# A change to a kernel

A Trainium2 kernel in Tile for eight cores. Each change is traced through the code before it is run; then its result is given, and at the end why.

## The inputs

From the reference program:

~~~python
kernel_name = 'mk_flamingo_gated_d1_seqx_r4_180e52'
~~~

The reference program's inputs, by name, type and shape, before any split over the cores:

~~~text
x: bfloat16 [8, 512, 256]
ctx_768: bfloat16 [8, 512, 192]
g_xattn: bfloat16 [1]
g_ffn: bfloat16 [1]
L0_xattn_Wq: bfloat16 [256, 256]
L0_xattn_Wk: bfloat16 [256, 192]
L0_xattn_Wv: bfloat16 [256, 192]
L0_xattn_Wo: bfloat16 [256, 256]
L0_xattn_bo: bfloat16 [256]
L0_ffn_router_ln_scale: bfloat16 [256]
L0_ffn_router_ln_bias: bfloat16 [256]
L0_ffn_router_w: bfloat16 [8, 256]
L0_ffn_router_b: bfloat16 [8]
L0_ffn_expert_ln_scale: bfloat16 [8, 256]
L0_ffn_expert_ln_bias: bfloat16 [8, 256]
L0_ffn_w1: bfloat16 [8, 1024, 256]
L0_ffn_b1: bfloat16 [8, 1024]
L0_ffn_w2: bfloat16 [8, 256, 1024]
L0_ffn_b2: bfloat16 [8, 256]
~~~

## The kernel

This version passes the check below.

~~~python
import contextlib
import concourse.bass as bass
import concourse.tile as tile
from concourse import mybir
from concourse.libnrt import PhysicalAddress, logical_to_physical_core_id
from concourse.replica_groups import get_dma_mask_from_physical
ACT = mybir.ActivationFunctionType
ALU = mybir.AluOpType
AX = mybir.AxisListType
BF = mybir.dt.bfloat16
F16 = mybir.dt.float16
F32 = mybir.dt.float32
I32 = mybir.dt.int32
U32 = mybir.dt.uint32
ENG = mybir.EngineType
PSUM = bass.MemoryType.PSUM
GROUPS = [list(range(8))]
S8 = ("core_a", "core_b", "hbm")
def input_shard_spec():
    return {
        "x": (S8, None, None),
        "ctx_768": (S8, None, None),
        "L0_ffn_expert_ln_scale": (S8, None),
        "L0_ffn_expert_ln_bias": (S8, None),
        "L0_ffn_w1": (S8, None, None),
        "L0_ffn_b1": (S8, None),
        "L0_ffn_w2": (S8, None, None),
        "L0_ffn_b2": (S8, None),
    }
def kernel(tc, ins, outs):
    nc = tc.nc
    out = outs[0][:]
    ins = {k: a[:] for k, a in ins.items()}
    v, g, s, pe, sp = nc.vector, nc.gpsimd, nc.scalar, nc.tensor, nc.sync
    with (
        tc.tile_pool(name="const", bufs=1) as cp,
        tc.tile_pool(name="work", bufs=1) as wp,
        tc.tile_pool(name="wt", bufs=1) as wtp,
    ):
        x_sb = cp.tile([128, 4, 256], BF, name="x_sb")
        ctx_sb = cp.tile([128, 4, 192], BF, name="ctx_sb")
        wq_sb = cp.tile([128, 2, 256], BF, name="wq_sb")
        wk_sb = cp.tile([128, 2, 192], BF, name="wk_sb")
        wv_sb = cp.tile([128, 2, 192], BF, name="wv_sb")
        wo_sb = cp.tile([128, 2, 256], BF, name="wo_sb")
        w1_sb = cp.tile([128, 8, 256], BF, name="w1_sb")
        w2_sb = cp.tile([128, 2, 1024], BF, name="w2_sb")
        ident = cp.tile([128, 128], BF, name="ident")
        nident = cp.tile([128, 128], BF, name="nident")
        tri = cp.tile([128, 128], BF, name="tri")
        ones = cp.tile([128, 128], BF, name="ones")
        zz = cp.tile([128, 512], BF, name="zz")
        mhalf = cp.tile([128, 4], F32, name="mhalf")
        vec = cp.tile([14, 128], BF, name="vec")
        vecr = cp.tile([6, 128], BF, name="vecr")
        g2 = cp.tile([128, 2], BF, name="g2")
        bo_sb = cp.tile([1, 256], BF, name="bo_sb")
        rw_sb = cp.tile([8, 256], BF, name="rw_sb")
        rb_bc = cp.tile([128, 8], BF, name="rb_bc")
        iota = cp.tile([128, 1025], F16, name="iota")
        iota32 = cp.tile([128, 1025], I32, name="iota32")
        ap = tc.alloc_tile_pool(name="attn", bufs=1)
        vaug = ap.tile([128, 4, 4, 65], BF, name="vaug")
        kT = [ap.tile([128, 512], BF, name=f"kT{p}") for p in range(2)]
        qT = [ap.tile([128, 512], BF, name=f"qT{h}") for h in range(4)]
        mine1 = wtp.tile([128, 2062], BF, name="mine1")
        mine2 = wtp.tile([128, 2048], BF, name="mine2")
        wall1 = wtp.tile([128, 8, 2062], BF, name="wall1")
        wall2 = wtp.tile([128, 8, 2048], BF, name="wall2")
        yes = [wp.tile([128, 2, 512], BF, name=f"ye{j}") for j in range(2)]
        rec = [nc.dram_tensor(f"slot_records{j}", [1024, 2], F32)[:] for j in range(8)]
        manual = contextlib.ExitStack()
        manual.enter_context(tc.manual_schedule(engines={ENG.PE, ENG.Activation, ENG.DVE, ENG.Pool, ENG.SP}))
        sp.dma_start(x_sb[:], ins["x"][0].rearrange("(p i) d -> p i d", i=4))
        s.dma_start(ctx_sb[:], ins["ctx_768"][0].rearrange("(p i) d -> p i d", i=4))
        sp.dma_start(wk_sb[:], ins["L0_xattn_Wk"].rearrange("(e p) d -> p e d", p=128))
        s.dma_start(wq_sb[:], ins["L0_xattn_Wq"].rearrange("(e p) d -> p e d", p=128))
        sp.dma_start(w1_sb[:], ins["L0_ffn_w1"][0].rearrange("(t p) d -> p t d", p=128))
        s.dma_start(wv_sb[:], ins["L0_xattn_Wv"].rearrange("(e p) d -> p e d", p=128))
        sp.dma_start(w2_sb[:], ins["L0_ffn_w2"][0].rearrange("(t p) h -> p t h", p=128))
        sp.dma_start(g2[:, 0:1], ins["g_xattn"].unsqueeze(0).to_broadcast([128, 1]))
        sp.dma_start(g2[:, 1:2], ins["g_ffn"].unsqueeze(0).to_broadcast([128, 1]))
        sp.dma_start(bo_sb[:], ins["L0_xattn_bo"].unsqueeze(0))
        sp.dma_start(wo_sb[:], ins["L0_xattn_Wo"].rearrange("(e p) d -> p e d", p=128))
        sp.dma_start(rw_sb[:], ins["L0_ffn_router_w"])
        sp.dma_start(rb_bc[:], ins["L0_ffn_router_b"].unsqueeze(0).to_broadcast([128, 8]))
        v.memset(zz[:], 0.0)
        for t in rec:
            sp.dma_start(t.rearrange("(q s) w -> q (s w)", q=16), zz[0:16, 0:256].bitcast(F32))
        v.memset(ident[:], 0.0)
        g.affine_select(out=ident[:], in_=ident[:], compare_op=ALU.not_equal, fill=1.0, base=0, pattern=[[-1, 128]], channel_multiplier=1)
        for off, n, src in (
            (0, 8, ins["L0_ffn_b1"][0]),
            (8, 2, ins["L0_ffn_expert_ln_scale"][0]),
            (10, 2, ins["L0_ffn_expert_ln_bias"][0]),
            (12, 2, ins["L0_ffn_b2"][0]),
        ):
            g.dma_start(vec[off : off + n, :], src.rearrange("(r c) -> r c", c=128))
        v.memset(mhalf[:], -0.5)
        for h in range(4):
            o = 64 - h % 2 * 64
            v.memset(qT[h][o : o + 64, :], 0.0)
        class Norm:
            def __init__(self, src, eps, one_plus, name):
                self.src, self.eps, self.op = src, eps, one_plus
                self.st = wp.tile([128, 4, 6], F32, name=name + "_st")
                self.mv = wp.tile([128, 4, 2], F32, name=name + "_mv")
                self.ve = wp.tile([128, 4], F32, name=name + "_ve")
                self.rs = wp.tile([128, 4], F32, name=name + "_rs")
                self.mr = wp.tile([128, 4], F32, name=name + "_mr")
            def stats(self, j):
                p = slice(2 * j, 2 * j + 2)
                for i in (2 * j, 2 * j + 1):
                    v.bn_stats(out=self.st[:, i, :], in_=self.src(i))
                for i in (2 * j, 2 * j + 1):
                    v.bn_aggr(out=self.mv[:, i, :], in_=self.st[:, i, :])
                v.tensor_scalar(out=self.ve[:, p], in0=self.mv[:, p, 1], scalar1=self.op, scalar2=self.eps, op0=ALU.mult, op1=ALU.add)
                g.tensor_tensor(out=self.rs[:, p], in0=self.ve[:, p], in1=mhalf[:, p], op=ALU.pow)
        with (
            tc.tile_pool(name="ps_x1", bufs=2, space=PSUM) as ps_x1,
            tc.tile_pool(name="ps_b", bufs=3, space=PSUM) as ps_b,
            tc.tile_pool(name="ps_c", bufs=3, space=PSUM) as ps_c,
        ):
            def B():
                return ps_b.tile([128, 512], F32, name="pb")
            def C():
                return ps_c.tile([128, 512], F32, name="pc")
            def as_bf(t):
                return t[:].bitcast(BF)
            def transpose_pair(src, dst, j, alloc=C):
                t = as_bf(alloc())
                for k in range(2):
                    for i in range(2):
                        pe.transpose(t[:, k * 256 + i * 128 : k * 256 + (i + 1) * 128], src[:, 2 * j + i, k * 128 : (k + 1) * 128], ident[:])
                v.tensor_copy(dst[:, :, j * 256 : (j + 1) * 256], t[:, 0:512].rearrange("p (k t) -> p k t", k=2))
            def sq_weight(src, name, copy, alloc=C):
                w = ap.tile([128, 2, 256], BF, name=name)
                t = as_bf(alloc())
                for k in range(2):
                    for e in range(2):
                        pe.transpose(t[:, (k * 2 + e) * 128 : (k * 2 + e + 1) * 128], src[:, e, k * 128 : (k + 1) * 128], ident[:])
                copy(w[:].rearrange("p k e -> p (k e)"), t[:, 0:512])
                return w
            def kv_weight(src, name, copy):
                w = ap.tile([96, 2, 256], BF, name=name)
                t = as_bf(C())
                for k in range(2):
                    for e in range(2):
                        pe.transpose(t[0:96, (k * 2 + e) * 128 : (k * 2 + e + 1) * 128], src[:, e, k * 96 : (k + 1) * 96], ident[:])
                copy(w[:].rearrange("p k e -> p (k e)"), t[0:96, 0:512])
                return w
            def warm(n, t):
                for _ in range(n):
                    pe.matmul(t[:], lhsT=zz[:, 0:128], rhs=zz[:], start=True, stop=True)
            def own_w1(k, copy):
                t = as_bf(C())
                for h in range(8):
                    pe.transpose(t[:, h * 128 : (h + 1) * 128], w1_sb[:, h, k * 128 : (k + 1) * 128], ident[:])
                copy(mine1[:, k * 1024 : (k + 1) * 1024], t)
            def pair_mm(p, wT, xT, alloc):
                m = alloc()
                for k in range(2):
                    pe.matmul(m[:], lhsT=wT[:, k, p * 128 : (p + 1) * 128], rhs=xT[:, k, :], start=k == 0, stop=k == 1)
                return m
            def head_copy(copy, dst, m, h):
                o = h % 2 * 64
                copy(dst[h][o : o + 64, :], m[o : o + 64, :])
            early = B()
            warm(4, early)
            x1 = wp.tile([128, 4, 256], F32, name="x1")
            xp1 = [ps_x1.tile([128, 512], F32, name="px") for _ in range(2)]
            for j in range(2):
                pe.matmul(xp1[j][:], lhsT=ident[:], rhs=x_sb[:, 2 * j : 2 * j + 2, :], start=True, stop=True)
            xn = ap.tile([128, 4, 256], BF, name="xn")
            n1 = Norm(lambda i: x_sb[:, i, :], 1e-5, 1.0, "ln1")
            n1.stats(0)
            n1.stats(1)
            for off, src in ((0, ins["L0_ffn_router_ln_scale"]), (2, ins["L0_ffn_router_ln_bias"]), (4, ins["L0_xattn_bo"])):
                g.dma_start(vecr[off : off + 2, :], src.rearrange("(r c) -> r c", c=128))
            cT = ap.tile([96, 2, 512], BF, name="cT")
            t = as_bf(C())
            for k in range(2):
                for i in range(4):
                    pe.transpose(t[0:96, k * 512 + i * 128 : k * 512 + (i + 1) * 128], ctx_sb[:, i, k * 96 : (k + 1) * 96], ident[:])
            for k in range(2):
                s.copy(cT[:, k, :], t[0:96, k * 512 : (k + 1) * 512])
            wkT = kv_weight(wk_sb, "wkT", s.copy)
            wqT = sq_weight(wq_sb, "wqT", s.copy, B)
            for i in range(4):
                v.tensor_scalar(out=xn[:, i, :], in0=x_sb[:, i, :], scalar1=n1.mv[:, i, 0:1], scalar2=n1.rs[:, i : i + 1], op0=ALU.subtract, op1=ALU.mult)
            xT = ap.tile([128, 2, 512], BF, name="xT")
            transpose_pair(xn, xT, 0)
            transpose_pair(xn, xT, 1)
            tokid = cp.tile([128, 4], I32, name="tokid")
            bot = ap.tile([128, 256], BF, name="bot")
            coll = contextlib.ExitStack()
            cc = coll.enter_context(tc.collective(replica_groups=GROUPS, shared_outs=[wall1[:], wall2[:]], sems=2))
            tg = cp.tile([128, 2], F32, name="tg")
            on = ap.tile([128, 4, 4, 64], BF, name="on")
            onv = on[:].rearrange("p i h d -> p i (h d)")
            oT = ap.tile([128, 2, 512], BF, name="oT")
            pT = [ap.tile([128, 4, 512], BF, name=f"pT{h}") for h in range(4)]
            rs = wp.tile([128, 4, 4], F32, name="rs")
            def probs(h, kt):
                sc = B()
                pe.matmul(sc[:], lhsT=kT[h // 2][:, kt * 128 : (kt + 1) * 128], rhs=qT[h][:], start=True, stop=True)
                s.activation(pT[h][:, kt, :], sc[:], ACT.Exp, scale=0.125)
            def probs_half(h, kt, j):
                sc = B()
                for u in range(2):
                    pe.matmul(sc[:, u * 256 : (u + 1) * 256], lhsT=kT[h // 2][:, (kt + u) * 128 : (kt + u + 1) * 128], rhs=qT[h][:, j * 256 : (j + 1) * 256], start=True, stop=True)
                s.activation(pT[h][:, kt : kt + 2, j * 256 : (j + 1) * 256], sc[:].rearrange("p (u t) -> p u t", u=2), ACT.Exp, scale=0.125)
            os = {}
            def values(h, lo=0, hi=4, alloc=C):
                o = os[h, lo] = alloc()
                for i in range(lo, hi):
                    for kt in range(4):
                        pe.matmul(o[:, i * 65 : (i + 1) * 65], lhsT=pT[h][:, kt, i * 128 : (i + 1) * 128], rhs=vaug[:, kt, h, :], start=kt == 0, stop=kt == 3)
            def normalise(h, lo=0, hi=4):
                n = hi - lo
                ov = os[h, lo][:, lo * 65 : hi * 65].rearrange("p (i d) -> p i d", i=n)
                v.reciprocal(rs[:, h, lo:hi], ov[:, :, 64])
                v.scalar_tensor_tensor(out=on[:, lo:hi, h, :], in0=ov[:, :, 0:64], scalar=tg[:, 0:1], in1=rs[:, h, lo:hi].unsqueeze(2).to_broadcast([128, n, 64]), op0=ALU.mult, op1=ALU.mult)
            def heads_to_rows(k, lo=0, hi=4):
                t = as_bf(C())
                for i in range(lo, hi):
                    pe.transpose(t[:, i * 128 : (i + 1) * 128], onv[:, i, k * 128 : (k + 1) * 128], ident[:])
                v.tensor_copy(oT[:, k, lo * 128 : hi * 128], t[:, lo * 128 : hi * 128])
            def own_w2(hh, copy):
                t = as_bf(C())
                for h in range(4):
                    for k in range(2):
                        pe.transpose(t[:, (h * 2 + k) * 128 : (h * 2 + k + 1) * 128], w2_sb[:, k, (hh * 4 + h) * 128 : (hh * 4 + h + 1) * 128], ident[:])
                copy(mine2[:, hh * 1024 : (hh + 1) * 1024], t)
            def project_v(i):
                m = C()
                for j in range(2):
                    for k in range(2):
                        pe.matmul(m[:, j * 256 : (j + 1) * 256], lhsT=cT[:, k, (i + j) * 128 : (i + j + 1) * 128], rhs=wvT[:, k, :], start=k == 0, stop=k == 1)
                v.tensor_copy(vaug[:, i : i + 2, :, 0:64], m[:].rearrange("p (j h d) -> p j h d", j=2, h=4))
            def x1_of(i):
                return xp1[i // 2][:, (i % 2) * 256 : (i % 2 + 1) * 256]
            def project_bias():
                for j in range(2):
                    pe.matmul(xp1[j][:], lhsT=ones[:], rhs=bot[:].unsqueeze(1).to_broadcast([128, 2, 256]), start=False, stop=True, skip_group_check=True)
            def project_o(k, j):
                for i in (2 * j, 2 * j + 1):
                    pe.matmul(x1_of(i), lhsT=oT[:, k, i * 128 : (i + 1) * 128], rhs=woT[:, k, :], start=False, stop=True, skip_group_check=True)
            def router_bias():
                for k in range(2):
                    pe.matmul(lps[0][:, 0:32].rearrange("p (i e) -> p i e", i=4), lhsT=bob[:, k : k + 1].to_broadcast([128, 128]), rhs=rwc[:, k : k + 1, :].to_broadcast([128, 4, 8]), start=k == 0, stop=True, skip_group_check=True)
            def router_o(k, j):
                for i in (2 * j, 2 * j + 1):
                    pe.matmul(lps[0][:, i * 8 : (i + 1) * 8], lhsT=oT[:, k, i * 128 : (i + 1) * 128], rhs=wor[:, k, :], start=False, stop=True, skip_group_check=True)
            mk = [pair_mm(0, wkT, cT, B)]
            s.copy(kT[0][:], mk[0][:])
            mq = [pair_mm(0, wqT, xT, B)]
            head_copy(s.copy, qT, mq[0], 0)
            own_w1(0, v.tensor_copy)
            head_copy(v.tensor_copy, qT, mq[0], 1)
            probs(0, 0)
            own_w1(1, v.tensor_copy)
            t = as_bf(C())
            pe.transpose(t[:, 0:14], vec[:], ident[0:14, 0:14])
            v.tensor_copy(mine1[:, 2048:2062], t[:, 0:14])
            i1 = cc.remote_dma_broadcast_einops(wall1[:], mine1[:], remote_sem=cc.sems[0], repeat="R p f -> S p R f")
            g.memset(vaug[:, :, :, 64], 1.0)
            probs(0, 1)
            mk.append(pair_mm(1, wkT, cT, C))
            v.tensor_copy(kT[1][:], mk[1][:])
            probs(0, 2)
            mq.append(pair_mm(1, wqT, xT, C))
            head_copy(v.tensor_copy, qT, mq[1], 2)
            probs(0, 3)
            own_w2(0, v.tensor_copy)
            s.activation(tg[:], g2[:], ACT.Tanh)
            probs(1, 0)
            wvT = kv_weight(wv_sb, "wvT", v.tensor_copy)
            head_copy(s.copy, qT, mq[1], 3)
            probs(1, 1)
            own_w2(1, s.copy)
            i2 = cc.remote_dma_broadcast_einops(wall2[:], mine2[:], remote_sem=cc.sems[1], repeat="R p f -> S p R f")
            v.memset(ones[:], 1.0)
            v.memset(tri[:], 0.0)
            g.affine_select(out=tri[:], in_=tri[:], compare_op=ALU.is_ge, fill=1.0, base=0, pattern=[[-1, 128]], channel_multiplier=1)
            probs(1, 2)
            project_v(0)
            probs(1, 3)
            project_v(2)
            rps = as_bf(C())
            for k in range(2):
                pe.transpose(rps[:, k * 8 : (k + 1) * 8], rw_sb[:, k * 128 : (k + 1) * 128], ident[0:8, 0:8])
            pe.transpose(rps[:, 16:22], vecr[:], ident[0:6, 0:6])
            rv = cp.tile([128, 22], F32, name="rv")
            rwm = cp.tile([128, 2, 8], F32, name="rwm")
            rvb = cp.tile([128, 22], BF, name="rvb")
            rwb = cp.tile([128, 2, 8], BF, name="rwb")
            bob = cp.tile([128, 2], BF, name="bob")
            std1 = wp.tile([128, 4], F32, name="std1")
            v.tensor_copy(rv[:], rps[:, 0:22])
            for k in range(2):
                g.tensor_scalar(out=rwm[:, k, :], in0=rv[:, k * 8 : (k + 1) * 8], scalar1=rv[:, 16 + k : 17 + k], scalar2=None, op0=ALU.mult)
            g.tensor_copy(rwb[:], rwm[:])
            g.tensor_copy(rvb[:], rv[:])
            g.tensor_scalar(out=bob[:], in0=rv[:, 20:22], scalar1=tg[:, 0:1], scalar2=None, op0=ALU.mult)
            g.tensor_tensor(out=std1[:], in0=n1.ve[:], in1=n1.rs[:], op=ALU.mult)
            g.memset(bot[:], 0.0)
            g.tensor_scalar(out=bot[0:1, :], in0=bo_sb[:], scalar1=tg[0:1, 0:1], scalar2=None, op0=ALU.mult)
            g.iota(iota32[:], pattern=[[1, 1025]], base=0, channel_multiplier=0)
            g.tensor_copy(iota[:], iota32[:])
            g.iota(tokid[:], pattern=[[128, 4]], base=0, channel_multiplier=1)
            for a in yes:
                g.memset(a[:], 0.0)
            probs(2, 0)
            probs(2, 1)
            values(0)
            normalise(0)
            woT = sq_weight(wo_sb, "woT", v.tensor_copy)
            probs(2, 2)
            values(1)
            normalise(1)
            probs(2, 3)
            rwc = cp.tile([128, 2, 8], BF, name="rwc")
            wor = cp.tile([128, 2, 8], BF, name="wor")
            rb = cp.tile([128, 8], F32, name="rb")
            lgx = wp.tile([128, 4, 8], F32, name="lgx")
            rmp = C()
            for k in range(2):
                pe.matmul(rmp[:, 0:8], lhsT=ones[:], rhs=rwb[:, k, :], start=k == 0, stop=k == 1)
            for k in range(2):
                pe.matmul(rmp[:, 8:16], lhsT=rvb[:, 18 + k : 19 + k].to_broadcast([128, 128]), rhs=rvb[:, k * 8 : (k + 1) * 8], start=k == 0, stop=k == 1)
            v.scalar_tensor_tensor(out=rwc[:], in0=rmp[:, 0:8].unsqueeze(1).to_broadcast([128, 2, 8]), scalar=-1.0 / 256, in1=rwm[:], op0=ALU.mult, op1=ALU.add)
            v.tensor_tensor(out=rb[:], in0=rmp[:, 8:16], in1=rb_bc[:], op=ALU.add)
            probs_half(3, 0, 0)
            heads_to_rows(0)
            probs_half(3, 2, 0)
            wop = C()
            for k in range(2):
                for c in range(2):
                    pe.matmul(wop[:, k * 8 : (k + 1) * 8], lhsT=wo_sb[:, c, k * 128 : (k + 1) * 128], rhs=rwc[:, c, :], start=c == 0, stop=c == 1)
            for i in range(4):
                for k in range(2):
                    pe.matmul(wop[:, 16 + i * 8 : 24 + i * 8], lhsT=xT[:, k, i * 128 : (i + 1) * 128], rhs=rwc[:, k, :], start=k == 0, stop=k == 1)
            v.tensor_copy(wor[:].rearrange("p k e -> p (k e)"), wop[:, 0:16])
            v.tensor_tensor(out=lgx[:], in0=wop[:, 16:48].rearrange("p (i e) -> p i e", i=4), in1=std1[:].unsqueeze(2).to_broadcast([128, 4, 8]), op=ALU.mult)
            probs_half(3, 0, 1)
            values(2)
            normalise(2)
            probs_half(3, 2, 1)
            wtmp = wp.tile([128, 1], F32, name="wtmp")
            s.activation(wtmp[:], pT[3][:, 3, 511:512], ACT.Gelu)
            lps = [B()]
            values(3, 0, 2, B)
            normalise(3, 0, 2)
            project_bias()
            values(3, 2, 4, B)
            normalise(3, 2, 4)
            for j in range(2):
                project_o(0, j)
            heads_to_rows(1, 0, 2)
            heads_to_rows(1, 2, 4)
            router_bias()
            for j in range(2):
                router_o(0, j)
            for j in range(2):
                project_o(1, j)
            for j in range(2):
                router_o(1, j)
            idle = B()
            warm(6, idle)
            z = wp.tile([128, 4, 256], BF, name="z")
            n2 = Norm(x1_of, 1e-5 * 1e-6, 1.0 + 1e-6, "ln2")
            raw = wp.tile([128, 4, 8], F32, name="raw")
            lg = wp.tile([128, 4, 8], F32, name="lg")
            m8 = wp.tile([128, 4, 8], F32, name="m8")
            ix = wp.tile([128, 4, 8], U32, name="ix")
            ixf = wp.tile([128, 4, 2], F32, name="ixf")
            eq = wp.tile([128, 2, 4, 8], BF, name="eq")
            mask = wp.tile([128, 4, 8], BF, name="mask")
            dl = wp.tile([128, 4], F32, name="dl")
            th = wp.tile([128, 4], F32, name="th")
            ci = wp.tile([1, 16], I32, name="ci")
            good = wp.tile([1, 1], I32, name="good")
            cnt = wp.tile([128, 8], F32, name="cnt")
            base = wp.tile([128, 9], F32, name="base")
            q1 = wp.tile([128, 4, 8], F32, name="q1")
            pos = wp.tile([128, 4, 8], F32, name="pos")
            ok = wp.tile([128, 16], F32, name="ok")
            okb = wp.tile([128, 16], BF, name="okb")
            okm = wp.tile([128, 1], BF, name="okm")
            def apply(j):
                p = slice(2 * j, 2 * j + 2)
                v.scalar_tensor_tensor(out=n2.mr[:, p], in0=n2.mv[:, p, 0], scalar=-1.0, in1=n2.rs[:, p], op0=ALU.mult, op1=ALU.mult)
                for i in (2 * j, 2 * j + 1):
                    s.activation(z[:, i, :], x1_of(i), ACT.Identity, scale=n2.rs[:, i : i + 1], bias=n2.mr[:, i : i + 1])
            def logits(j):
                p = slice(2 * j, 2 * j + 2)
                v.tensor_tensor(out=raw[:, p, :], in0=lps[0][:, j * 16 : j * 16 + 16].rearrange("p (i e) -> p i e", i=2), in1=lgx[:, p, :], op=ALU.add)
            def top2(j):
                p, tiles = slice(2 * j, 2 * j + 2), (2 * j, 2 * j + 1)
                for i in tiles:
                    v.scalar_tensor_tensor(out=lg[:, i, :], in0=raw[:, i, :], scalar=n2.rs[:, i : i + 1], in1=rb[:], op0=ALU.mult, op1=ALU.add)
                for i in tiles:
                    v.max(m8[:, i, :], lg[:, i, :])
                for i in tiles:
                    v.max_index(ix[:, i, :], m8[:, i, :], lg[:, i, :])
                v.tensor_copy(ixf[:, p, :], ix[:, p, 0:2])
                for r in range(2):
                    v.tensor_tensor(out=eq[:, r, p], in0=iota[:, 0:8].unsqueeze(1).to_broadcast([128, 2, 8]), in1=ixf[:, p, r : r + 1].to_broadcast([128, 2, 8]), op=ALU.is_equal)
                v.tensor_tensor(out=mask[:, p, :], in0=eq[:, 0, p], in1=eq[:, 1, p], op=ALU.add)
            def keep_x1():
                for j in range(2):
                    s.copy(x1[:, 2 * j : 2 * j + 2, :].rearrange("p i d -> p (i d)"), xp1[j][:])
            def counts():
                cps = C()
                pps = C()
                for i in range(4):
                    pe.matmul(cps[:, 0:8], lhsT=ones[:], rhs=mask[:, i, :], start=i == 0, stop=i == 3)
                pe.matmul(pps[:, 0:32], lhsT=tri[:], rhs=mask[:].rearrange("p i e -> p (i e)"), start=True, stop=True)
                for i in range(3):
                    n = 3 - i
                    pe.matmul(pps[:, (i + 1) * 8 : 32].rearrange("p (i e) -> p i e", e=8), lhsT=ones[:], rhs=mask[:, i : i + 1, :].to_broadcast([128, n, 8]), start=False, stop=True, skip_group_check=True)
                v.tensor_scalar(out=ci[:, 0:8], in0=cps[0:1, 0:8], scalar1=1.0, scalar2=None, op0=ALU.max)
                v.scalar_tensor_tensor(out=q1[:], in0=pps[:, 0:32].rearrange("p (i e) -> p i e", e=8), scalar=1.0, in1=mask[:], op0=ALU.add, op1=ALU.mult)
                v.tensor_copy(cnt[:], cps[:, 0:8])
                v.memset(base[:, 0:1], 0.0)
                v.tensor_tensor_scan(out=base[:, 1:9], data0=ones[:, 0:8], data1=cnt[:], initial=0.0, op0=ALU.mult, op1=ALU.add)
                v.tensor_copy(ci[:, 8:16], base[0:1, 0:8])
                v.tensor_copy(pos[:].rearrange("p i e -> p (i e)"), pps[:, 0:32])
                v.tensor_tensor(out=dl[:], in0=m8[:, :, 1], in1=m8[:, :, 0], op=ALU.subtract)
                s.activation(th[:], dl[:], ACT.Tanh, scale=0.5)
            rsv = rs[:].rearrange("p h i -> p (h i)")
            g.tensor_scalar(out=ok[:], in0=rsv, scalar1=2.0**-60, scalar2=None, op0=ALU.is_ge)
            g.tensor_scalar(out=okb[:], in0=rsv, scalar1=2.0**60, scalar2=None, op0=ALU.is_le)
            g.tensor_tensor(out=okb[:], in0=ok[:], in1=okb[:], op=ALU.mult)
            n2.stats(0)
            n2.stats(1)
            v.tensor_reduce(out=okm[:], in_=okb[:], axis=AX.X, op=ALU.min)
            okp = C()
            pe.matmul(okp[:, 0:1], lhsT=ones[:], rhs=okm[:], start=True, stop=True)
            warm(3, idle)
            logits(0)
            logits(1)
            v.tensor_scalar(out=good[:], in0=okp[0:1, 0:1], scalar1=1.0, scalar2=None, op0=ALU.max)
            apply(0)
            top2(0)
            apply(1)
            top2(1)
            keep_x1()
            flag = nc.values_load(good[0:1, 0:1], engines=[ENG.PE, ENG.Activation, ENG.DVE, ENG.Pool], min_val=1, max_val=128,
                                  skip_runtime_bounds_check_because="a count of 128 partitions, at least 1")
            with tc.If(flag < 128):
                negmax = wp.tile([128, 512], BF, name="negmax")
                mx = wp.tile([128, 4], BF, name="mx")
                v.memset(negmax[:], 0.0)
                v.memset(nident[:], 0.0)
                g.affine_select(out=nident[:], in_=nident[:], compare_op=ALU.not_equal, fill=-1.0, base=0, pattern=[[-1, 128]], channel_multiplier=1)
                for h in range(4):
                    for i in range(4):
                        m = B()
                        pe.matmul(m[:], lhsT=qT[h][:, i * 128 : (i + 1) * 128], rhs=kT[h // 2][:], start=True, stop=True)
                        v.tensor_reduce(out=mx[:, i : i + 1], in_=m[:], axis=AX.X, op=ALU.max)
                    nm = C()
                    for i in range(4):
                        pe.matmul(nm[:, i * 128 : (i + 1) * 128], lhsT=mx[:, i : i + 1].to_broadcast([128, 128]), rhs=nident[:], start=True, stop=True)
                    s.copy(negmax[0:1, :], nm[0:1, :])
                    for kt in range(4):
                        m = B()
                        pe.matmul(m[:], lhsT=kT[h // 2][:, kt * 128 : (kt + 1) * 128], rhs=qT[h][:], start=True, stop=False)
                        pe.matmul(m[:], lhsT=ones[:], rhs=negmax[:], start=False, stop=True)
                        s.activation(pT[h][:, kt, :], m[:], ACT.Exp, scale=0.125)
                    values(h)
                    normalise(h)
                xp1[:] = [ps_x1.tile([128, 512], F32, name="px") for _ in range(2)]
                lps[0] = B()
                for j in range(2):
                    pe.matmul(xp1[j][:], lhsT=ident[:], rhs=x_sb[:, 2 * j : 2 * j + 2, :], start=True, stop=True)
                project_bias()
                router_bias()
                for k in range(2):
                    heads_to_rows(k)
                    for j in range(2):
                        project_o(k, j)
                        router_o(k, j)
                for j in range(2):
                    n2.stats(j)
                    logits(j)
                    apply(j)
                    top2(j)
                keep_x1()
                s.activation(wtmp[:], pT[3][:, 3, 511:512], ACT.Gelu)
            counts()
            warm(3, C())
            cc.wait_inc(cc.sems[0], i1, acquire=[wall1[:]])
            cc.wait_inc(cc.sems[1], i2, acquire=[wall2[:]])
            coll.close()
        ap.release()
        nv = {}
        def load_counts(a, b):
            _, vals = nc.values_load_multi_w_load_instructions(
                ci[0:1, a:b], engines=[ENG.PE, ENG.Activation, ENG.DVE], min_val=1, max_val=512,
                skip_runtime_bounds_check_because="a count of 512 tokens, at least 1")
            for e, val in zip(range(a, b), vals):
                for q in (v, pe, s):
                    q.move_shape([q.shape_register(e)], [[(1, val)]])
        pgT = wp.tile([128, 8, 512], BF, name="pgT")
        yT = wp.tile([128, 2, 1536], BF, name="yT")
        y = wp.tile([128, 8, 256], BF, name="y")
        every = [wp.tile([128, 8, 256], BF, name=f"every{i}") for i in range(4)]
        wv32 = wp.tile([128, 8, 14], F32, name="wv32")
        slot = wp.tile([128, 2, 4], F32, name="slot")
        with (
            tc.tile_pool(name="hid", bufs=2, reuse_waits="tile") as hp,
            tc.tile_pool(name="sel", bufs=3, reuse_waits="tile") as selp,
            tc.tile_pool(name="ps_x", bufs=2, space=PSUM, reuse_waits="tile") as ps_x,
            tc.tile_pool(name="ps_h", bufs=3, space=PSUM, reuse_waits="tile") as ps_h,
            tc.tile_pool(name="ps_y", bufs=2, space=PSUM, reuse_waits="tile") as ps_y,
            tc.tile_pool(name="ps_g", bufs=1, space=PSUM, reuse_waits="tile") as ps_g,
        ):
            P, xg, hid, xp, yp = {}, {}, {}, {}, {}
            def dyn(q, ap_, e):
                return ap_.shape_from_register(q.shape_register(e))
            def select(e):
                P[e] = selp.tile([128, 4, 512], BF, name="P")
                for i in range(4):
                    v.tensor_scalar(out=dyn(v, P[e][:, i, :], e), in0=dyn(v, iota[:, 1:513], e), scalar1=q1[:, i, e : e + 1], scalar2=None, op0=ALU.is_equal)
            def dispatch(e, k, i):
                if i == 0:
                    xp[e, k] = ps_x.tile([128, 512], F32, name="xp")
                pe.matmul(dyn(pe, xp[e, k][:], e), lhsT=z[:, i, k * 128 : (k + 1) * 128], rhs=dyn(pe, P[e][:, i, :], e), start=i == 0, stop=i == 3)
            def gathered(e, k):
                if k == 0:
                    xg[e] = selp.tile([128, 2, 512], BF, name="xg")
                v.tensor_scalar(out=dyn(v, xg[e][:, k, :], e), in0=dyn(v, xp[e, k][:], e), scalar1=wv32[:, e, 8 + k : 9 + k], scalar2=wv32[:, e, 10 + k : 11 + k], op0=ALU.mult, op1=ALU.add)
            def first(e, h):
                if h == 0:
                    hid[e] = hp.tile([128, 8, 512], BF, name="hT")
                m = ps_h.tile([128, 512], F32, name="hp")
                for k in range(2):
                    pe.matmul(dyn(pe, m[:], e), lhsT=wall1[:, e, k * 1024 + h * 128 : k * 1024 + (h + 1) * 128], rhs=dyn(pe, xg[e][:, k, :], e), start=k == 0, stop=k == 1)
                s.activation(dyn(s, hid[e][:, h, :], e), dyn(s, m[:], e), ACT.Gelu, bias=wv32[:, e, h : h + 1])
            def second(e, k, h):
                if h == 0:
                    yp[e, k] = ps_y.tile([128, 512], F32, name="yp")
                pe.matmul(dyn(pe, yp[e, k][:], e), lhsT=wall2[:, e, h * 256 + k * 128 : h * 256 + (k + 1) * 128], rhs=dyn(pe, hid[e][:, h, :], e), start=h == 0, stop=h == 7)
            def biased(e, k):
                v.tensor_scalar(out=dyn(v, yes[e % 2][:, k, :], e), in0=dyn(v, yp[e, k][:], e), scalar1=wv32[:, e, 12 + k : 13 + k], scalar2=None, op0=ALU.add)
            def pack(e, k):
                v.tensor_copy(yT[:, k, bass.ds(bv[e], 512)], yes[e % 2][:, k, :])
            pay = wp.tile([128, 2, 4, 2], F32, name="pay")
            slotu = wp.tile([128, 2, 4], U32, name="slotu")
            sg = wp.tile([128, 8, 2], F32, name="sg")
            sg8 = wp.tile([128, 8, 8, 2], F32, name="sg8")
            def record_slots():
                pb = wp.tile([128, 4, 8], F32, name="pb")
                t8 = wp.tile([128, 2, 4, 8], F32, name="t8")
                v.tensor_tensor(out=pb[:], in0=pos[:], in1=base[:, 0:8].unsqueeze(1).to_broadcast([128, 4, 8]), op=ALU.add)
                v.tensor_tensor(out=t8[:], in0=pb[:].unsqueeze(1).to_broadcast([128, 2, 4, 8]), in1=eq[:], op=ALU.mult)
                v.tensor_reduce(out=slot[:], in_=t8[:], axis=AX.X, op=ALU.add)
                v.tensor_copy(slotu[:], slot[:])
                for r in range(2):
                    g.tensor_copy(pay[:, r, :, 0], tokid[:])
                    v.tensor_scalar(out=pay[:, r, :, 1], in0=th[:], scalar1=0.5 if r else -0.5, scalar2=0.5, op0=ALU.mult, op1=ALU.add)
                for r in range(2):
                    for i in range(4):
                        g.indirect_dma_start(rec[r * 4 + i], bass.IndirectOffsetOnAxis(ap=slotu[:, r, i : i + 1], axis=0), pay[:, r, i, :], None)
                for j, t in enumerate(rec):
                    sp.dma_start(sg8[:, j], t.rearrange("(c p) w -> p c w", p=128))
            def gather_records():
                v.tensor_reduce(out=sg[:], in_=sg8[:].rearrange("p j c w -> p c w j"), axis=AX.X, op=ALU.add)
            def combine_cols(c):
                v.tensor_scalar(out=pgT[:, c, :], in0=iota[:, 0:512], scalar1=sg[:, c, 0:1], scalar2=sg[:, c, 1:2], op0=ALU.is_equal, op1=ALU.mult)
            load_counts(0, 1)
            select(0)
            v.tensor_copy(wv32[:], wall1[:, :, 2048:2062])
            load_counts(1, 4)
            select(1)
            for k in range(2):
                for i in range(4):
                    dispatch(0, k, i)
            gathered(0, 0)
            gathered(0, 1)
            select(2)
            for e in range(8):
                for h in range(8):
                    first(e, h)
                    k = h // 4
                    if e > 0:
                        second(e - 1, k, h % 4 * 2)
                        second(e - 1, k, h % 4 * 2 + 1)
                        if e < 6:
                            dispatch(e + 2, k, h % 4)
                    else:
                        for i in range(2):
                            dispatch(1 + k, h % 4 // 2, h % 2 * 2 + i)
                    if 5 <= e < 7 and h % 2:
                        if e == 5 and h == 1:
                            gather_records()
                        combine_cols((e - 5) * 4 + h // 2)
                    if h % 4 == 3:
                        if e > 0:
                            biased(e - 1, k)
                            if e < 6:
                                gathered(e + 2, k)
                        else:
                            gathered(1 + k, 0)
                            gathered(1 + k, 1)
                            if k == 0:
                                select(3)
                                record_slots()
                    if h == 0 and 0 < e < 5:
                        select(e + 3)
                if e > 0:
                    for k in range(2):
                        pack(e - 1, k)
                if e == 0:
                    load_counts(4, 8)
                    _, bv = nc.values_load_multi_w_load_instructions(
                        ci[0:1, 8:16], engines=[ENG.DVE], min_val=0, max_val=1024,
                        skip_runtime_bounds_check_because="a prefix sum of counts that add up to 1024")
            for k in range(2):
                for h in range(8):
                    second(7, k, h)
                biased(7, k)
                pack(7, k)
        res = wp.tile([128, 4, 256], BF, name="res")
        with (
            tc.tile_pool(name="ps_ty", bufs=4, space=PSUM, reuse_waits="tile") as ps_ty,
            tc.tile_pool(name="ps_o", bufs=4, space=PSUM, reuse_waits="tile") as ps_o,
        ):
            op = [ps_o.tile([128, 256], F32, name="op") for _ in range(4)]
            def rows_of(k):
                for p in range(2):
                    t = as_bf(ps_ty.tile([128, 512], F32, name="ty"))
                    for c in range(4):
                        pe.transpose(t[:, c * 128 : (c + 1) * 128], yT[:, k, (p * 4 + c) * 128 : (p * 4 + c + 1) * 128], ident[:])
                    (s.copy if p else v.tensor_copy)(y[:, p * 4 : p * 4 + 4, k * 128 : (k + 1) * 128], t[:, 0:512].rearrange("p (c d) -> p c d", c=4))
            def combine(i, lo, hi):
                for c in range(8):
                    pe.matmul(op[i][:, lo:hi], lhsT=pgT[:, c, i * 128 : (i + 1) * 128], rhs=y[:, c, lo:hi], start=c == 0, stop=c == 7)
                if hi == 256:
                    v.scalar_tensor_tensor(out=res[:, i, :], in0=op[i][:], scalar=tg[:, 1:2], in1=x1[:, i, :], op0=ALU.mult, op1=ALU.add)
            rows_of(0)
            combine(0, 0, 128)
            rows_of(1)
            combine(1, 0, 128)
            combine(0, 128, 256)
            combine(1, 128, 256)
            combine(2, 0, 256)
            combine(3, 0, 256)
            manual.close()
            by_tile = out.rearrange("b (p i) d -> i p b d", i=4)
            with tc.collective(replica_groups=GROUPS, shared_outs=[t[:] for t in every], sems=4) as cc:
                for arm in tc.SwitchCoreId([ENG.Pool, ENG.SP], n=128):
                    rank = arm.logical % 8
                    chip = arm.logical - rank
                    phys = [logical_to_physical_core_id(chip + r, arm.node_id_4) for r in range(8)]
                    masks = [get_dma_mask_from_physical(phys[r], phys[0]) for r in range(1, 8)]
                    if rank:
                        to = PhysicalAddress.from_phys(phys[0], node_id=arm.node_id_4)
                        for i in range(4):
                            cc.remote_dma(every[i][:, rank, :], res[:, i, :], remote_sem=cc.sems[i],
                                          pid=to.pnc, routing_id=to.rid, dma_engine_mask=masks[rank - 1])
                    else:
                        cc.wait_entry_barrier(synchronizes=[t[:] for t in every])
                        for i in range(4):
                            sp.dma_start(by_tile[i][:, 0, :], res[:, i, :])
                            cc.wait_inc(cc.sems[i], sum(m.bit_count() for m in masks), acquire=[every[i][:]])
                            sp.dma_start(by_tile[i][:, 1:8, :], every[i][:, 1:8, :])
~~~

## The check

Each version is built for the chip and then run in the instruction-level simulator with its race detector on. The run must end, and the outputs must be finite and agree with the reference within bounds. A version can fail by a data race, a semaphore race, a deadlock, NaN or inf, wrong values, a read of memory that it has not written, or a refusal by the build. The simulator fills memory that was never written with NaN and refuses most reads of bytes that still belong to an earlier tile. Tile gives a tile its slot at its first write; tiles of one tag take their slots in the order in which the code first writes them, while other ready work may be reordered; a deadlock over slots is found when the kernel is built.

## Change 1, to the kernel above

~~~diff
--- before.py
+++ after.py
@@ -369,6 +369,7 @@
             idle = B()
             warm(6, idle)
             z = wp.tile([128, 4, 256], BF, name="z")
+            wv32 = wp.tile([128, 8, 14], F32, name="wv32")
             n2 = Norm(x1_of, 1e-5 * 1e-6, 1.0 + 1e-6, "ln2")
             raw = wp.tile([128, 4, 8], F32, name="raw")
             lg = wp.tile([128, 4, 8], F32, name="lg")
@@ -381,33 +382,45 @@
             th = wp.tile([128, 4], F32, name="th")
             ci = wp.tile([1, 16], I32, name="ci")
             good = wp.tile([1, 1], I32, name="good")
-            cnt = wp.tile([128, 8], F32, name="cnt")
+            cp40 = wp.tile([128, 40], F32, name="cp40")
             base = wp.tile([128, 9], F32, name="base")
             q1 = wp.tile([128, 4, 8], F32, name="q1")
-            pos = wp.tile([128, 4, 8], F32, name="pos")
             ok = wp.tile([128, 16], F32, name="ok")
             okb = wp.tile([128, 16], BF, name="okb")
             okm = wp.tile([128, 1], BF, name="okm")
-            def apply(j):
+            def mean_rstd(j):
                 p = slice(2 * j, 2 * j + 2)
                 v.scalar_tensor_tensor(out=n2.mr[:, p], in0=n2.mv[:, p, 0], scalar=-1.0, in1=n2.rs[:, p], op0=ALU.mult, op1=ALU.mult)
+            def apply(j):
                 for i in (2 * j, 2 * j + 1):
                     s.activation(z[:, i, :], x1_of(i), ACT.Identity, scale=n2.rs[:, i : i + 1], bias=n2.mr[:, i : i + 1])
             def logits(j):
                 p = slice(2 * j, 2 * j + 2)
                 v.tensor_tensor(out=raw[:, p, :], in0=lps[0][:, j * 16 : j * 16 + 16].rearrange("p (i e) -> p i e", i=2), in1=lgx[:, p, :], op=ALU.add)
-            def top2(j):
-                p, tiles = slice(2 * j, 2 * j + 2), (2 * j, 2 * j + 1)
-                for i in tiles:
+            def scale_logits(j):
+                for i in (2 * j, 2 * j + 1):
                     v.scalar_tensor_tensor(out=lg[:, i, :], in0=raw[:, i, :], scalar=n2.rs[:, i : i + 1], in1=rb[:], op0=ALU.mult, op1=ALU.add)
-                for i in tiles:
+            def top2():
+                scale_logits(0)
+                for i in range(2):
                     v.max(m8[:, i, :], lg[:, i, :])
-                for i in tiles:
+                mean_rstd(1)
+                scale_logits(1)
+                for i in range(2):
                     v.max_index(ix[:, i, :], m8[:, i, :], lg[:, i, :])
-                v.tensor_copy(ixf[:, p, :], ix[:, p, 0:2])
-                for r in range(2):
-                    v.tensor_tensor(out=eq[:, r, p], in0=iota[:, 0:8].unsqueeze(1).to_broadcast([128, 2, 8]), in1=ixf[:, p, r : r + 1].to_broadcast([128, 2, 8]), op=ALU.is_equal)
-                v.tensor_tensor(out=mask[:, p, :], in0=eq[:, 0, p], in1=eq[:, 1, p], op=ALU.add)
+                for i in range(2, 4):
+                    v.max(m8[:, i, :], lg[:, i, :])
+                v.tensor_copy(ixf[:, 0:2, :], ix[:, 0:2, 0:2])
+                for i in range(2, 4):
+                    v.max_index(ix[:, i, :], m8[:, i, :], lg[:, i, :])
+                for j in range(2):
+                    p = slice(2 * j, 2 * j + 2)
+                    if j:
+                        v.tensor_copy(ixf[:, p, :], ix[:, p, 0:2])
+                        v.tensor_tensor(out=mask[:, 0:2, :], in0=eq[:, 0, 0:2], in1=eq[:, 1, 0:2], op=ALU.add)
+                    for r in range(2):
+                        v.tensor_tensor(out=eq[:, r, p], in0=iota[:, 0:8].unsqueeze(1).to_broadcast([128, 2, 8]), in1=ixf[:, p, r : r + 1].to_broadcast([128, 2, 8]), op=ALU.is_equal)
+                v.tensor_tensor(out=mask[:, 2:4, :], in0=eq[:, 0, 2:4], in1=eq[:, 1, 2:4], op=ALU.add)
             def keep_x1():
                 for j in range(2):
                     s.copy(x1[:, 2 * j : 2 * j + 2, :].rearrange("p i d -> p (i d)"), xp1[j][:])
@@ -422,19 +435,16 @@
                     pe.matmul(pps[:, (i + 1) * 8 : 32].rearrange("p (i e) -> p i e", e=8), lhsT=ones[:], rhs=mask[:, i : i + 1, :].to_broadcast([128, n, 8]), start=False, stop=True, skip_group_check=True)
                 v.tensor_scalar(out=ci[:, 0:8], in0=cps[0:1, 0:8], scalar1=1.0, scalar2=None, op0=ALU.max)
                 v.scalar_tensor_tensor(out=q1[:], in0=pps[:, 0:32].rearrange("p (i e) -> p i e", e=8), scalar=1.0, in1=mask[:], op0=ALU.add, op1=ALU.mult)
-                v.tensor_copy(cnt[:], cps[:, 0:8])
-                v.memset(base[:, 0:1], 0.0)
-                v.tensor_tensor_scan(out=base[:, 1:9], data0=ones[:, 0:8], data1=cnt[:], initial=0.0, op0=ALU.mult, op1=ALU.add)
-                v.tensor_copy(ci[:, 8:16], base[0:1, 0:8])
-                v.tensor_copy(pos[:].rearrange("p i e -> p (i e)"), pps[:, 0:32])
-                v.tensor_tensor(out=dl[:], in0=m8[:, :, 1], in1=m8[:, :, 0], op=ALU.subtract)
-                s.activation(th[:], dl[:], ACT.Tanh, scale=0.5)
+                v.tensor_copy(cp40[:, 0:32], pps[:, 0:32])
+                v.tensor_copy(cp40[:, 32:40], cps[:, 0:8])
             rsv = rs[:].rearrange("p h i -> p (h i)")
             g.tensor_scalar(out=ok[:], in0=rsv, scalar1=2.0**-60, scalar2=None, op0=ALU.is_ge)
             g.tensor_scalar(out=okb[:], in0=rsv, scalar1=2.0**60, scalar2=None, op0=ALU.is_le)
             g.tensor_tensor(out=okb[:], in0=ok[:], in1=okb[:], op=ALU.mult)
             n2.stats(0)
             n2.stats(1)
+            cc.wait_inc(cc.sems[0], i1, acquire=[wall1[:]])
+            v.tensor_copy(wv32[:], wall1[:, :, 2048:2062])
             v.tensor_reduce(out=okm[:], in_=okb[:], axis=AX.X, op=ALU.min)
             okp = C()
             pe.matmul(okp[:, 0:1], lhsT=ones[:], rhs=okm[:], start=True, stop=True)
@@ -442,11 +452,10 @@
             logits(0)
             logits(1)
             v.tensor_scalar(out=good[:], in0=okp[0:1, 0:1], scalar1=1.0, scalar2=None, op0=ALU.max)
+            mean_rstd(0)
             apply(0)
-            top2(0)
+            top2()
             apply(1)
-            top2(1)
-            keep_x1()
             flag = nc.values_load(good[0:1, 0:1], engines=[ENG.PE, ENG.Activation, ENG.DVE, ENG.Pool], min_val=1, max_val=128,
                                   skip_runtime_bounds_check_because="a count of 128 partitions, at least 1")
             with tc.If(flag < 128):
@@ -485,29 +494,27 @@
                 for j in range(2):
                     n2.stats(j)
                     logits(j)
+                mean_rstd(0)
+                top2()
+                for j in range(2):
                     apply(j)
-                    top2(j)
-                keep_x1()
                 s.activation(wtmp[:], pT[3][:, 3, 511:512], ACT.Gelu)
             counts()
-            warm(3, C())
-            cc.wait_inc(cc.sems[0], i1, acquire=[wall1[:]])
+            keep_x1()
             cc.wait_inc(cc.sems[1], i2, acquire=[wall2[:]])
             coll.close()
         ap.release()
         nv = {}
-        def load_counts(a, b):
+        def load_counts(q, engine, a, b):
             _, vals = nc.values_load_multi_w_load_instructions(
-                ci[0:1, a:b], engines=[ENG.PE, ENG.Activation, ENG.DVE], min_val=1, max_val=512,
+                ci[0:1, a:b], engines=[engine], min_val=1, max_val=512,
                 skip_runtime_bounds_check_because="a count of 512 tokens, at least 1")
             for e, val in zip(range(a, b), vals):
-                for q in (v, pe, s):
-                    q.move_shape([q.shape_register(e)], [[(1, val)]])
+                q.move_shape([q.shape_register(e)], [[(1, val)]])
         pgT = wp.tile([128, 8, 512], BF, name="pgT")
         yT = wp.tile([128, 2, 1536], BF, name="yT")
         y = wp.tile([128, 8, 256], BF, name="y")
         every = [wp.tile([128, 8, 256], BF, name=f"every{i}") for i in range(4)]
-        wv32 = wp.tile([128, 8, 14], F32, name="wv32")
         slot = wp.tile([128, 2, 4], F32, name="slot")
         with (
             tc.tile_pool(name="hid", bufs=2, reuse_waits="tile") as hp,
@@ -552,9 +559,14 @@
             sg = wp.tile([128, 8, 2], F32, name="sg")
             sg8 = wp.tile([128, 8, 8, 2], F32, name="sg8")
             def record_slots():
+                v.memset(base[:, 0:1], 0.0)
+                v.tensor_tensor_scan(out=base[:, 1:9], data0=ones[:, 0:8], data1=cp40[:, 32:40], initial=0.0, op0=ALU.mult, op1=ALU.add)
+                v.tensor_tensor(out=dl[:], in0=m8[:, :, 1], in1=m8[:, :, 0], op=ALU.subtract)
+                s.activation(th[:], dl[:], ACT.Tanh, scale=0.5)
+                v.tensor_copy(ci[:, 8:16], base[0:1, 0:8])
                 pb = wp.tile([128, 4, 8], F32, name="pb")
                 t8 = wp.tile([128, 2, 4, 8], F32, name="t8")
-                v.tensor_tensor(out=pb[:], in0=pos[:], in1=base[:, 0:8].unsqueeze(1).to_broadcast([128, 4, 8]), op=ALU.add)
+                v.tensor_tensor(out=pb[:], in0=cp40[:, 0:32].rearrange("p (i e) -> p i e", e=8), in1=base[:, 0:8].unsqueeze(1).to_broadcast([128, 4, 8]), op=ALU.add)
                 v.tensor_tensor(out=t8[:], in0=pb[:].unsqueeze(1).to_broadcast([128, 2, 4, 8]), in1=eq[:], op=ALU.mult)
                 v.tensor_reduce(out=slot[:], in_=t8[:], axis=AX.X, op=ALU.add)
                 v.tensor_copy(slotu[:], slot[:])
@@ -570,16 +582,17 @@
                 v.tensor_reduce(out=sg[:], in_=sg8[:].rearrange("p j c w -> p c w j"), axis=AX.X, op=ALU.add)
             def combine_cols(c):
                 v.tensor_scalar(out=pgT[:, c, :], in0=iota[:, 0:512], scalar1=sg[:, c, 0:1], scalar2=sg[:, c, 1:2], op0=ALU.is_equal, op1=ALU.mult)
-            load_counts(0, 1)
+            load_counts(v, ENG.DVE, 0, 1)
+            load_counts(pe, ENG.PE, 0, 8)
+            load_counts(s, ENG.Activation, 0, 8)
             select(0)
-            v.tensor_copy(wv32[:], wall1[:, :, 2048:2062])
-            load_counts(1, 4)
-            select(1)
+            load_counts(v, ENG.DVE, 1, 4)
             for k in range(2):
                 for i in range(4):
                     dispatch(0, k, i)
             gathered(0, 0)
             gathered(0, 1)
+            select(1)
             select(2)
             for e in range(8):
                 for h in range(8):
@@ -614,7 +627,7 @@
                     for k in range(2):
                         pack(e - 1, k)
                 if e == 0:
-                    load_counts(4, 8)
+                    load_counts(v, ENG.DVE, 4, 8)
                     _, bv = nc.values_load_multi_w_load_instructions(
                         ci[0:1, 8:16], engines=[ENG.DVE], min_val=0, max_val=1024,
                         skip_runtime_bounds_check_because="a prefix sum of counts that add up to 1024")
~~~

### Trace

**Step 1. The hunks, in order.**
- `wv32` is allocated earlier, in the same pool `wp`.
- `cnt` and `pos` go. `cp40` [128, 40] F32 replaces them.
- `apply` loses its `n2.mr` write, which becomes `mean_rstd`. `top2` becomes one interleaved function over four tiles.
- `counts` loses the scan, `ci[:, 8:16]`, `dl` and `th`.
- `cc.wait_inc(cc.sems[0], i1, ...)` and the `wv32` copy move before `okm`.
- The normal path calls `mean_rstd(0)`, `apply(0)`, `top2()`, `apply(1)`. Its `keep_x1()` is removed.
- The `tc.If` body is reordered too. Its `keep_x1()` is removed.
- After `counts()`, `warm(3, C())` goes and a single `keep_x1()` is added.
- `load_counts` takes one engine per call.
- `record_slots` takes over the scan, `dl`, `th` and `ci[:, 8:16]`.
- `select(1)` moves behind `gathered(0, 1)`, and PE and ACT load all eight counts at once.

**Step 2. Space and `cp40`.** `cnt` (32 B) and `pos` (128 B) a partition give way to `cp40` (160 B), so the total is unchanged. Columns 0:32 are written from `pps`, 32:40 from `cps`. The readers are `data1=cp40[:, 32:40]` and `cp40[:, 0:32].rearrange(...)`, both in `record_slots`, after `counts()`. The two copies read PSUM on DVE, which is legal. Closed.

**Step 3. Is `top2` complete?** Order on DVE: `lg` 0,1; `m8` 0,1; `mr` 2:4; `lg` 2,3; `ix` 0,1; `m8` 2,3; `ixf` 0:2; `ix` 2,3. In the loop, j=0 writes `eq[:, 0, 0:2]` and `eq[:, 1, 0:2]`. At j=1, `ixf` 2:4 is copied, `mask[:, 0:2]` is formed from both halves already written, then `eq` 2:4. The last line forms `mask[:, 2:4]`. Each `max_index` follows its own `max`. Every row is covered.

**Step 4. `n2.mr`.** Normal path: `mean_rstd(0)` precedes `apply(0)`, and `mean_rstd(1)` inside `top2()` precedes `apply(1)`. In the branch, both `stats` come first, then `mean_rstd(0)`, `top2()`, and both `apply` calls. No column of `mr` is read before its write on either path.

**Step 5. Can the earlier wait hang?** The broadcast `i1` is issued much earlier, right after `mine1[:, 2048:2062]` is written, and no sender needs anything that follows the moved wait. The wait appears once still, for the same `i1` and `sems[0]`. The `wv32` copy reads `wall1` after `acquire=[wall1[:]]`, so the read has its acquire. `sems[1]` is still waited on before `coll.close()`. No cycle arises.

**Step 6. Count registers.** `load_counts(v, ENG.DVE, 0, 1)` precedes `select(0)`; DVE counts 1 to 3 load before `gathered(0, 0)`, `select(1)` and `select(2)`; counts 4 to 7 load at the end of e=0, before `select(4)` at e=1, h=0. `select(3)` at e=0, h=3 uses register 3, which is loaded. PE and ACT have 0 to 7 before any `dispatch` or `first`. `ci[:, 0:8]` is written in `counts()`. `ci[:, 8:16]` is written in `record_slots` at e=0, h=3, ahead of the `bv` load. All are written before they are read.

**Step 7. Does `th` on ACT block the pipeline?** ACT meets it after `first(0, 3)`. It needs `dl` from DVE, which follows `gathered(1, 0)`, `gathered(1, 1)` and `select(3)`. Those need dispatches of expert 1, issued on PE at h=0 to 3, and PE's `first(0, 0..3)` needs only ACT work ahead of `th`. `dispatch(1, ...)` needs `P[1]`, now written after `gathered(0, 1)`, which needs only expert 0. The first writes of tag `P` stay 0, 1, 2, and `P[3]` takes the slot of `P[0]` after its dispatches. No cycle here.

**Step 8. Which tiles does the moved `keep_x1` read?** It does `s.copy(x1[...], xp1[j][:])`, with `xp1` looked up when the Python line runs. The `tc.If` body contains `xp1[:] = [ps_x1.tile([128, 512], F32, name="px") for _ in range(2)]`. Tracing the body replaces the list contents whether or not the chip takes the branch. The old `keep_x1()` before `flag` saw the first two tiles; the old one in the body saw the new two. The single call now comes after the body, so it names the new pair only.

**Step 9. Are the new tiles written on the path taken?** Their only writers are in the body: `pe.matmul(xp1[j][:], lhsT=ident[:], ...)`, `project_bias()` and `project_o(k, j)`. The body runs when `flag < 128`. `good` counts partitions whose sixteen reciprocals `rs` lie within 2^-60 and 2^60. With ordinary `setup_float32` inputs, scores scaled by 0.125 should give sums over 512 keys far inside that range, so the count is 128 and the branch is skipped. The new pair is then never written.

**Step 10. What lies in those bytes?** `ps_x1` has `bufs=2`, so the new pair has to reuse the two slots of the first pair. The right x1 sums may well lie there if tile 0 and tile 1 get the same slots again, and on the chip the values could come out right. But on the skipped path those bytes were last written under the first `px` tiles. The check refuses most reads of bytes that still belong to an earlier tile. Does anything else write the new pair before `s.copy`? `counts()` writes only `C()` tiles, and nothing between touches `xp1`. Nothing closes the suspicion.

**Step 11. Did the earlier code have such a read?** After the body it read `mask`, `m8`, `eq`, `z` and `x1`, all tiles allocated outside and written on both paths. `lps[0]` is also rebound in the body, but `logits` reads it only before the `If` or inside it. So `keep_x1` is the one read of a branch-only tile, and it is new.

**Step 12. Weighing.** The reordered `top2`, the moved wait, the registers and `th` hold. The one fault is the ACT copy of the rebound `xp1` tiles, met on every run that skips the branch. The doubt is whether slot reuse lets the read through as the old data in the same place. The forecast is a refused read of bytes that still hold the earlier `px` tiles.

Verdict before the run: it reads memory that it has not written, or goes out of bounds (chance of passing: 23 in 100).

### Result

The version read memory that it had not written, or went out of bounds.

~~~text
concourse.bass_interp.WorkerFailure: Worker process crashed during simulation: 2 (exit code 1), 3 (exit code 1), 4 (exit code 1), 6 (exit code 1)
Worker 2 raised RuntimeError: Attempt to read data for psum tensor px_897 (id: 92) accessed memory that's potentially conflicting with
- px_193 (line 171, id: 2)
(The other workers' errors are in this exception's `raised`, and on stderr.)
~~~

## Trying a fix

Steps 8 to 10 name this fault. Worker 2's `px_897` (id 92) is a tile of the pair allocated in the `tc.If` body, and `px_193` (id 2, line 171) is one of the first pair. The moved `keep_x1()` needs one pair that is written on both paths.

~~~diff
--- before.py
+++ after.py
@@ -481,5 +481,4 @@
                     values(h)
                     normalise(h)
-                xp1[:] = [ps_x1.tile([128, 512], F32, name="px") for _ in range(2)]
                 lps[0] = B()
                 for j in range(2):
~~~

`xp1` now names the first pair on both paths, so the single `keep_x1()` reads written tiles. In the branch, the full-bank matmuls with `start=True` overwrite both tiles after the earlier `apply` reads, which Tile orders. `ps_x1` still holds two tiles, so no space is added. `lps[0]` has no reader after the branch. The remaining risk is a second fault in the moved wait, the count loads or `record_slots`, which the crash could have hidden. Chance of passing: 85 in 100.

The patched version passed the check.

The patched version passed, so no second fault showed in this check; it was not run on a chip. The patch cures the fault: the single late copy now reads tiles written on both paths. It gives up no part of the change, and no slot-level overlap, since `bufs=2` already bound the new pair to the first pair's slots. `lps[0] = B()` also rebinds, but needs no mending: nothing reads it after the body. Whether the run entered the branch is not printed.

## Why change 1 failed

The deciding rule, that most reads of bytes still belonging to an earlier tile are refused, an ACT copy's here, is the simulator's, from the check and the message. The first kernel has the same rebinding line. It was protected there by two `keep_x1()` calls: one before `flag`, on the first pair, and one inside the body, on the new pair.

On a chip the banks hold the x1 sums, and the values are right if each new tile got the matching slot. The message does not tell which slot each received, so harm is not settled.

The trace in hindsight. Steps 8, 9 and 10 decided it, and they hold where the forecast rests on them. Step 10's "`counts()` writes only `C()` tiles" holds for PSUM alone: `counts()` also writes `ci`, `q1` and `cp40` in SBUF, none of which is the new pair. Step 9's "so the count is 128" rested on an estimate of the inputs; the printed error fits a skipped branch on worker 2, and the errors of workers 3, 4 and 6 are not printed. The doubt in step 12, whether slot reuse would let the read through, is settled: the simulator refuses it. The trace named no second fault. The patched version leaves the lines of steps 2 to 7 as they were, and it passed.

To carry over. When a read moves from before or inside a conditional block to after it, check whether the block rebinds the Python name to a fresh tile. Then check whether that tile is written on the path that skips the block.
